# A change to a kernel

A Trainium2 kernel in Tile. Each change is traced through the code before it is run; then its result is given, and at the end why.

## The inputs

The reference program's inputs, by name, type and shape:

~~~text
x: float32 [16, 128, 256]
ctx_2048: float32 [16, 128, 256]
L0_attn_Wq: float32 [256, 2048]
L0_attn_bq: float32 [2048]
L0_attn_Wcmp: float32 [256, 1]
L0_attn_bcmp: float32 [1]
L0_attn_Wk: float32 [256, 128]
L0_attn_bk: float32 [128]
L0_attn_Wv: float32 [256, 128]
L0_attn_bv: float32 [128]
L0_attn_Wlk: float32 [256, 2048]
L0_attn_blk: float32 [2048]
L0_attn_Wlv: float32 [256, 2048]
L0_attn_blv: float32 [2048]
L0_attn_qn_w: float32 [128]
L0_attn_kn_w: float32 [128]
L0_attn_Wo: float32 [2048, 256]
L0_attn_bo: float32 [256]
L0_xattn_Wq: float32 [256, 256]
L0_xattn_bq: float32 [256]
L0_xattn_Wkv: float32 [256, 512]
L0_xattn_bkv: float32 [512]
L0_xattn_Wp: float32 [256, 256]
L0_xattn_bp: float32 [256]
L0_ffn_w_gate_up: float32 [2048, 256]
L0_ffn_w_down: float32 [256, 1024]
L1_attn_Wq: float32 [256, 256]
L1_attn_Wk: float32 [256, 256]
L1_attn_Wv: float32 [256, 256]
L1_attn_Wo: float32 [256, 256]
L1_xattn_context_lens: int32 [1]
L1_xattn_Wq: float32 [256, 256]
L1_xattn_bq: float32 [256]
L1_xattn_gq: float32 [256]
L1_xattn_Wk: float32 [256, 256]
L1_xattn_bk: float32 [256]
L1_xattn_gk: float32 [256]
L1_xattn_Wv: float32 [256, 256]
L1_xattn_bv: float32 [256]
L1_xattn_Wk_img: float32 [256, 256]
L1_xattn_bk_img: float32 [256]
L1_xattn_gk_img: float32 [256]
L1_xattn_Wv_img: float32 [256, 256]
L1_xattn_bv_img: float32 [256]
L1_xattn_Wo: float32 [256, 256]
L1_xattn_bo: float32 [256]
L1_ffn_gate_w: float32 [16, 256]
L1_ffn_w1: float32 [16, 352, 256]
L1_ffn_w2: float32 [16, 256, 176]
L1_ffn_shared_w1: float32 [704, 256]
L1_ffn_shared_w2: float32 [256, 352]
~~~

## The kernel

This version passes the check below. Parts that the changes do not touch are left out, as marked.

~~~python
import math
from contextlib import ExitStack
import numpy as np
import concourse.bass as bass
import concourse.tile as tile
from concourse import mybir
from concourse._compat import with_exitstack
from concourse.masks import make_identity
F32 = mybir.dt.float32
BF16 = mybir.dt.bfloat16
U8 = mybir.dt.uint8
U16 = mybir.dt.uint16
AF = mybir.ActivationFunctionType
ALU = mybir.AluOpType
AX = mybir.AxisListType
PSUM = bass.MemoryType.PSUM
P = 128
HID = 256
NB = 16
NT = NB * P
NG = 4
G = 512
NEG = -1e30
ROUND = 12582912.0
def bc(ap, axis, n):
    a = ap.unsqueeze(axis)
    shape = list(a.shape)
    shape[axis] = n
    return a.to_broadcast(shape)
@with_exitstack
def decoder(ctx: ExitStack, tc: tile.TileContext, w: dict, out: bass.AP):
    nc = tc.nc
    const = ctx.enter_context(tc.tile_pool(name="const", bufs=1))
    stat = ctx.enter_context(tc.tile_pool(name="stat", bufs=4))
    def exp_tables():
        nc.scalar.preload_act_table_set("natural_log_exp_and_others")
    exp_tables()
    xT = [const.tile([P, 2, G], F32, name=f"xT{g}") for g in range(NG)]
    xs = [const.tile([P, HID], F32, name=f"x{t}") for t in range(NB)]
# ... lines 40 to 43 left out
    def xTt(t, k):
        return xT[t // 4][:, k, (t % 4) * P : (t % 4 + 1) * P]
    ident = const.tile([P, P], F32, name="ident")
    make_identity(nc, ident)
    ident16 = const.tile([P, P], BF16, name="ident16")
    nc.vector.tensor_copy(ident16, ident)
    eps5 = const.tile([P, 1], F32, name="eps5")
    nc.gpsimd.memset(eps5, 1e-5)
    eps6 = const.tile([P, 1], F32, name="eps6")
    nc.gpsimd.memset(eps6, 1e-6)
    def load_w(pool, name, engine=None):
        ap = w[name]
        k, n = ap.shape[0] // P, ap.shape[1]
        t = pool.tile([P, k, n], F32, name=f"w_{name}")
        (engine or nc.sync).dma_start(out=t, in_=ap.rearrange("(k p) n -> p k n", p=P))
        return t
    def load_row(pool, ap, name, tag=None, bufs=None):
        n = ap.shape[0]
        kw = {} if tag is None else {"tag": tag, "bufs": bufs}
        t = pool.tile([P, n], F32, name=name, **kw)
        nc.gpsimd.dma_start(out=t, in_=ap.partition_broadcast(P))
        return t
    def rsqrt(dst, src, scale, eps):
        nc.scalar.activation(dst, src, AF.Ln, bias=eps, scale=scale)
        nc.scalar.activation(dst, dst, AF.Exp, scale=-0.5)
    def norm(g, last=False):
        mv = stat.tile([P, 4, 2], F32, tag="ln_mv", name="ln_mv")
        for i in range(4):
            st = stat.tile([P, 6], F32, tag="ln_st", name="ln_st")
            nc.vector.bn_stats(out=st, in_=xs[4 * g + i])
            nc.vector.bn_aggr(out=mv[:, i, :], in_=st)
        rstd = stat.tile([P, 4], F32, tag="ln_rstd", name="ln_rstd")
# ... lines 76 to 83 left out
    def norm_T(g, k, psum, tag):
        pt = psum.tile([P, 4, P], F32, tag=tag, name="ln_pt")
        for i in range(4):
            nc.tensor.transpose(pt[:, i, :], xs[4 * g + i][:, k * P : (k + 1) * P], ident)
        nc.scalar.copy(xT[g][:, k, :], pt.rearrange("p a b -> p (a b)"))
    def layernorm(g, psum, tag, last=False):
        norm(g, last)
        if not last:
            for k in range(2):
                norm_T(g, k, psum, tag)
    def split3(a, parts):
        for n, part in enumerate(parts):
            nc.vector.tensor_copy(part, a)
            if n < 2:
                nc.vector.tensor_tensor(a, a, part, ALU.subtract)
    NH, D = 16, 128
    NC4 = P // 4
    NK = NC4 + P
    with ExitStack() as ph:
        pool = ph.enter_context(tc.tile_pool(name="l0a", bufs=1))
        wk = ph.enter_context(tc.tile_pool(name="l0a_k", bufs=2))
        ps = ph.enter_context(tc.tile_pool(name="l0a_ps", bufs=2, space=PSUM))
        wcmp = pool.tile([P, 2, 1], F32, name="wcmp")
        nc.sync.dma_start(out=wcmp, in_=w["L0_attn_Wcmp"].rearrange("(k p) n -> p k n", p=P))
        rope_t = pool.tile([P, 4, 32], F32, name="rope_t")
# ... lines 109 to 115 left out
        for hg in range(4):
            cols = slice(hg * G, (hg + 1) * G)
            for nm in ("Wlk", "Wq", "Wlv"):
                t = wts[nm, hg] = pool.tile([P, 2, G], F32, name=f"{nm}_{hg}")
                nc.sync.dma_start(
                    out=t, in_=w[f"L0_attn_{nm}"].rearrange("(k p) n -> p k n", p=P)[:, :, cols]
                )
            for nm in ("blk", "bq"):
                bias[nm, hg] = load_row(pool, w[f"L0_attn_{nm}"][cols], f"{nm}_{hg}")
            if hg == 0:
                wk_c = load_w(pool, "L0_attn_Wk")
                wv_c = load_w(pool, "L0_attn_Wv")
            t = wts["Wo", hg] = pool.tile([P, 4, HID], F32, name=f"Wo_{hg}")
            nc.sync.dma_start(out=t, in_=w["L0_attn_Wo"][cols, :].rearrange("(h p) n -> p h n", p=P))
        blv = pool.tile([P, NH], F32, name="blv")
# ... lines 131 to 134 left out
        mask = pool.tile([P, 2, NK], BF16, name="mask")
# ... lines 136 to 147 left out
        gains = pool.tile([P, 64], F32, name="gains")
        nc.vector.tensor_tensor(gains, qn[:, 64:128], kn[:, 64:128], ALU.mult)
        def rope_tables(gain, at, scale, name):
            a = pool.tile([P, 2, 32], F32, name=f"{name}_a")
            b = pool.tile([P, 2, 32], F32, name=f"{name}_b")
            cos, sin = rope_t[:, at, :], rope_t[:, at + 1, :]
            for o, s, wt, k in (
                (a[:, 0, :], cos, gain[:, 0:32], scale),
                (a[:, 1, :], sin, gain[:, 0:32], scale),
                (b[:, 0, :], sin, gain[:, 32:64], -scale),
                (b[:, 1, :], cos, gain[:, 32:64], scale),
            ):
                nc.vector.scalar_tensor_tensor(o, s, k, wt, ALU.mult, ALU.mult)
            return a, b
# ... lines 162 to 165 left out
        def rope(dst, y, tables):
            a, b = tables
            nh = y.shape[1]
            ta = wk.tile([P, 4, 2, 32], F32, tag="rope_a", name="rope_a")
            tb = wk.tile([P, 4, 2, 32], F32, tag="rope_b", name="rope_b")
# ... lines 171 to 179 left out
        entT = pool.tile([P, 2, NB * NC4], F32, name="entT")
        ckT = pool.tile([P, NB * NC4], F32, name="ckT")
        wcmp_b = pool.tile([P, 2, P], F32, name="wcmp_b")
        nc.vector.tensor_copy(wcmp_b, wcmp.to_broadcast([P, 2, P]))
        cvz = [pool.tile([P, 4, D], F32, name=f"cvz{n}") for n in range(3)]
        for t in cvz:
            nc.gpsimd.memset(t, 0.0)
        def entries(g):
            pl = ps.tile([P, NC4 * 4, 4], F32, tag="proj", name="pl")
            for k in range(2):
                nc.tensor.matmul(
                    pl.rearrange("p c r -> p (c r)"), lhsT=wcmp_b[:, k, :], rhs=xT[g][:, k, :], start=k == 0, stop=k == 1
                )
            lg = wk.tile([P, P, 4], F32, tag="big0", name="lg", bufs=1)
            nc.vector.tensor_scalar(lg, pl, bcmp, None, ALU.add)
            mx = wk.tile([P, P], F32, tag="mx0", name="mx0", bufs=1)
            nc.vector.tensor_reduce(mx, lg, AX.X, ALU.max)
            nc.vector.tensor_tensor(lg, lg, bc(mx, 2, 4), ALU.subtract)
            nc.scalar.activation(lg, lg, AF.Exp)
            nc.vector.tensor_reduce(mx, lg, AX.X, ALU.add)
            nc.vector.reciprocal(mx, mx)
            nc.vector.tensor_tensor(lg, lg, bc(mx, 2, 4), ALU.mult)
            for k in range(2):
                we = wk.tile([P, P, 4], F32, tag="big1", name="we", bufs=1)
                nc.gpsimd.tensor_tensor(we, lg, xT[g][:, k, :].rearrange("p (c r) -> p c r", r=4), ALU.mult)
                nc.vector.tensor_reduce(entT[:, k, g * P : (g + 1) * P], we, AX.X, ALU.add)
        def entry_keys(g):
            pk = ps.tile([P, D], F32, tag="proj", name="pk")
            for k in range(2):
                nc.tensor.matmul(
                    pk, lhsT=entT[:, k, g * P : (g + 1) * P], rhs=wk_c[:, k, :], start=k == 0, stop=k == 1
                )
            ck = wk.tile([P, 1, D], F32, tag="ck", name="ck", bufs=1)
            nc.vector.tensor_tensor(ck[:, 0, :], pk, bk_c, ALU.add)
            sq = wk.tile([P, D], F32, tag="cksq", name="cksq", bufs=1)
            ss = stat.tile([P, 1], F32, tag="ckss", name="ckss")
            nc.scalar.activation(sq, ck[:, 0, :], AF.Square, accum_out=ss)
            rs = stat.tile([P, 1], F32, tag="ckrs", name="ckrs")
            rsqrt(rs, ss, 1.0 / D, eps6)
            nc.vector.tensor_scalar(ck, ck, rs, None, ALU.mult)
            rope(ck, ck, rope_c)
            nc.vector.tensor_tensor(ck[:, 0, 64:128], ck[:, 0, 64:128], gains, ALU.mult)
            return ck
        def entry_keysT(g, ck):
            pt = ps.tile([P, P], F32, tag="tp", name="pt0")
            nc.tensor.transpose(pt, ck[:, 0, :], ident)
            nc.scalar.copy(ckT[:, g * P : (g + 1) * P], pt)
        def entry_values(b):
            pv = ps.tile([P, D], F32, tag="tp", name="pv0")
            for k in range(2):
                ent = wk.tile([P, 4, NC4], F32, tag="ent", name="ent")
                nc.gpsimd.tensor_copy(ent, bc(entT[:, k, b * NC4 : (b + 1) * NC4], 1, 4))
                nc.tensor.matmul(
                    pv, lhsT=ent.rearrange("p a b -> p (a b)"), rhs=wv_c[:, k, :], start=k == 0, stop=k == 1
                )
            for h in range(4):
                r = slice(NC4 * h, NC4 * h + NC4)
                nc.vector.tensor_tensor(cvz[b % 3][r, h, :], pv[r], bv_c[r], ALU.add)
        def project(b, hg, nm):
            pp = ps.tile([P, 4, D], F32, tag="proj", name="proj")
            for k in range(2):
                nc.tensor.matmul(
                    pp.rearrange("p h d -> p (h d)"), lhsT=xTt(b, k), rhs=wts[nm, hg][:, k, :], start=k == 0, stop=k == 1
                )
            return pp
        def normed(b, hg, st, nm, bn, n):
            pp = project(b, hg, nm)
            t = st[nm] = wk.tile([P, 4, D], F32, tag=f"raw_{nm}", name=f"raw_{nm}")
            nc.vector.tensor_tensor(t, pp, bias[bn, hg].rearrange("p (h d) -> p h d", h=4), ALU.add)
            sq = wk.tile([P, 4, D], F32, tag="sq", name="sq")
            nc.scalar.activation(sq, t, AF.Square)
            nc.vector.tensor_reduce(st["ss"][:, n, :], sq, AX.X, ALU.add)
            rope(t, t, (rope_k, rope_q)[n])
            if n == 0:
                nc.gpsimd.tensor_tensor(t[:, :, 64:128], t[:, :, 64:128], bc(gains, 1, 4), ALU.mult)
        def norms(st):
            rs = st["rs"] = stat.tile([P, 2, 4], F32, tag="rms_rs", name="rms_rs")
            rsqrt(rs, st["ss"], 1.0 / D, eps6)
            nc.gpsimd.tensor_tensor(st["Wlk"], st["Wlk"], bc(rs[:, 0, :], 2, D), ALU.mult)
        def values(b, hg, st):
            pp = project(b, hg, "Wlv")
            t = st["Wlv"] = wk.tile([P, 4, D], F32, tag="raw_Wlv", name="raw_Wlv", bufs=3)
            nc.scalar.copy(t, pp)
        def transposed(b, st):
            kT = st["kT"] = wk.tile([P, 4, NK], F32, tag="kT", name="kT")
            nc.gpsimd.tensor_copy(kT[:, :, 0:NC4], bc(ckT[:, b * NC4 : (b + 1) * NC4], 1, 4))
            qT = st["qT"] = wk.tile([P, 4, P], F32, tag="qT", name="qT")
            for nm, dst in (("Wlk", kT[:, :, NC4:NK]), ("Wq", qT)):
                pt = ps.tile([P, 4, P], F32, tag="tp", name="tp_qk")
                for h in range(4):
                    nc.tensor.transpose(pt[:, h, :], st[nm][:, h, :], ident)
                nc.scalar.copy(dst, pt)
        def scores(st):
            sc = ps.tile([P, 2, G], F32, tag="sc", name="sc", bufs=1)
            for j in range(2):
                nc.tensor.matmul(
                    sc[:, j, 0 : 2 * NK], lhsT=ident16, rhs=mask.rearrange("p a b -> p (a b)"), start=True, stop=False
                )
                for h in range(2):
                    nc.tensor.matmul(
                        sc[:, j, h * NK : (h + 1) * NK],
                        lhsT=st["qT"][:, 2 * j + h, :],
                        rhs=st["kT"][:, 2 * j + h, :],
                        start=False,
                        stop=h == 1,
                    )
            by_head = sc[:, :, 0 : 2 * NK].rearrange("p j (h k) -> p j h k", h=2)
            rq = st["rs"][:, 1, :]
            pair = rq.rearrange("p (j h) -> p j h", j=2)
            cs = wk.tile([P, 4, NC4], F32, tag="csc", name="csc")
            nc.vector.tensor_tensor(
                cs.rearrange("p (j h) k -> p j h k", j=2), by_head[:, :, :, 0:NC4], bc(pair, 3, NC4), ALU.mult
            )
            nm = stat.tile([P, 4], F32, tag="lm", name="lm")
            nc.vector.tensor_reduce(
                nm.rearrange("p (j h) -> p j h", j=2), by_head[:, :, :, NC4:NK], AX.X, ALU.max, negate=True
            )
            nc.vector.tensor_tensor(nm, nm, rq, ALU.mult)
            sums = stat.tile([P, 2, 4], F32, tag="sums", name="sums")
            pls = st["pls"] = wk.tile([P, 4, P], F32, tag="pls", name="pls")
            for h in range(4):
                nc.scalar.activation(
                    pls[:, h, :],
                    by_head[:, h // 2, h % 2, NC4:NK],
                    AF.Exp,
                    bias=nm[:, h : h + 1],
                    scale=rq[:, h : h + 1],
                    accum_out=sums[:, 1, h : h + 1],
                )
            t8 = stat.tile([P, 4, 8], F32, tag="t8", name="t8")
            rep = wk.tile([P, 4, NC4], F32, tag="crep", name="crep")
            for h in range(4):
                nc.vector.max(out=t8[:, h, :], in_=cs[:, h, :])
                nc.vector.match_replace(
                    out=rep[:, h, :], in_to_replace=t8[:, h, :], in_values=cs[:, h, :], imm_value=-3e38
                )
            m = stat.tile([P, 4], F32, tag="cm", name="cm")
            nc.vector.tensor_scalar_max(m, t8[:, :, 0], NEG * 1e-15)
            nc.vector.tensor_tensor(cs, cs, bc(m, 2, NC4), ALU.subtract)
            nc.scalar.activation(cs, cs, AF.Exp)
            pcs = st["pcs"] = wk.tile([P, 4, NC4], F32, tag="pcs", name="pcs")
            nc.vector.scalar_tensor_tensor(pcs, rep, -2e38, cs, ALU.is_lt, ALU.mult)
            nc.vector.tensor_reduce(sums[:, 0, :], pcs, AX.X, ALU.add)
            nc.vector.tensor_scalar_max(sums, sums, 1e-9)
            nc.vector.reciprocal(sums, sums)
            nc.gpsimd.tensor_tensor(pls, pls, bc(sums[:, 1, :], 2, P), ALU.mult)
            nc.gpsimd.tensor_tensor(pcs, pcs, bc(sums[:, 0, :], 2, NC4), ALU.mult)
        def weightsT(st):
            pt = ps.tile([P, 4, P], F32, tag="tp", name="tp_p")
            for h in range(4):
                nc.tensor.transpose(pt[:, h, :], st["pls"][:, h, :], ident)
            st["plT"] = wk.tile([P, 4, P], F32, tag="plT", name="plT")
            nc.scalar.copy(st["plT"], pt)
            pt = ps.tile([P, P], F32, tag="tp", name="tp_c")
            nc.tensor.transpose(pt, st["pcs"].rearrange("p h c -> p (h c)"), ident)
            st["pcT"] = wk.tile([P, P], F32, tag="pcT", name="pcT")
            nc.vector.tensor_copy(st["pcT"], pt)
        def contexts(b, st):
            pm = ps.tile([P, 4, P], F32, tag="pm", name="pm", bufs=1)
            for h in range(4):
                nc.tensor.matmul(pm[:, h, :], lhsT=st["Wlv"][:, h, :], rhs=st["plT"][:, h, :], start=True, stop=False)
                nc.tensor.matmul(pm[:, h, :], lhsT=cvz[b % 3][:, h, :], rhs=st["pcT"], start=False, stop=True)
            st["mT"] = wk.tile([P, 4, P], F32, tag="mT", name="mT")
            nc.scalar.activation(st["mT"], pm, AF.Copy, scale=0.5)
        outs = {}
        def output(b, hg, st):
            if hg == 0:
                outs[b] = ps.tile([P, HID], F32, tag="po", name="po", bufs=1)
            for h in range(4):
                nc.tensor.matmul(
                    outs[b],
                    lhsT=st["mT"][:, h, :],
                    rhs=wts["Wo", hg][:, h, :],
                    start=hg == 0 and h == 0,
                    stop=hg == 3 and h == 3,
                )
            if hg == 3:
                nc.vector.tensor_tensor(xs[b], xs[b], outs.pop(b), ALU.add)
        def output_bias():
            pb = ps.tile([P, HID], F32, tag="po", name="pb", bufs=1)
            for h in range(NH):
                rep = wk.tile([P, P], F32, tag="blv_b", name="blv_b")
                nc.gpsimd.tensor_copy(rep, blv[:, h : h + 1].to_broadcast([P, P]))
                nc.tensor.matmul(pb, lhsT=rep, rhs=wts["Wo", h // 4][:, h % 4, :], start=h == 0, stop=h == NH - 1)
            nc.vector.scalar_tensor_tensor(bo, pb, 0.5, bo, ALU.mult, ALU.add)
            for t in range(NB):
                nc.gpsimd.tensor_tensor(xs[t], xs[t], bo, ALU.add)
        steps = [(b, hg) for b in range(NB) for hg in range(4)]
        states, cks = {}, {}
        def at(n):
            return (*steps[n], states[n]) if 0 <= n < len(steps) else None
        with tc.manual_schedule(engines={mybir.EngineType.PE}):
            entries(0)
            for n in range(len(steps) + 6):
                if n < len(steps):
                    states[n] = {"ss": stat.tile([P, 2, 4], F32, tag="rms_ss", name="rms_ss")}
                new, before, third, fourth = (at(n - i) for i in range(4))
                if new:
                    normed(*new, "Wlk", "blk", 0)
                if fourth:
                    output(*fourth)
                if n == 6:
                    output_bias()
                if n == 1:
                    entry_keysT(0, cks.pop(0))
                if before:
                    transposed(before[0], before[2])
                if new:
                    normed(*new, "Wq", "bq", 1)
                    norms(new[2])
                if before:
                    scores(before[2])
                if third:
                    weightsT(third[2])
                if new:
                    values(*new)
                if n == 0:
                    cks[0] = entry_keys(0)
                if n % 4 == 1 and n // 4 < NB:
                    entry_values(n // 4)
                g, r = (n + 10) // 16, (n + 10) % 16
                if 1 <= g < NG:
                    if r == 0:
                        entries(g)
                    elif r == 2:
                        cks[g] = entry_keys(g)
                    elif r == 4:
                        entry_keysT(g, cks.pop(g))
                if third:
                    contexts(third[0], third[2])
                if n - 5 >= 0 and (n - 5) % 16 == 15:
                    layernorm((n - 5) // 16, ps, "tp")
                states.pop(n - 3, None)
    with ExitStack() as ph:
        pool = ph.enter_context(tc.tile_pool(name="l0x", bufs=1))
        kT = pool.tile([P, 8, NT], BF16, name="kT")
        vq = pool.tile([P, NB, HID], BF16, name="vq")
        sv = pool.tile([P, 2], F32, name="sv")
        wq = load_w(pool, "L0_xattn_Wq")
        bq = load_row(pool, w["L0_xattn_bq"], "bq_x")
        wp = load_w(pool, "L0_xattn_Wp")
        bp = load_row(pool, w["L0_xattn_bp"], "bp")
        rows3 = [pool.tile([P, 16, 64], BF16, name=f"rows3_{i}") for i in range(4)]
        for t in rows3:
            nc.gpsimd.memset(t, 0.0)
        qz = [pool.tile([P, 2, 8, P], BF16, name=f"qz{i}") for i in range(4)]
        for t in qz:
            nc.gpsimd.memset(t, 0.0)
        def quantised(wk, lhsT, weights, bias, scale, psum, tag):
            pq = psum.tile([P, 16, 16], F32, tag=tag, name="pq")
            for k in range(2):
                nc.tensor.matmul(
                    pq.rearrange("p h d -> p (h d)"), lhsT=lhsT(k), rhs=weights[:, k, :], start=k == 0, stop=k == 1
                )
            a = wk.tile([P, 16, 16], F32, tag="qa", name="qa", bufs=2)
            nc.vector.tensor_tensor(a, pq, bias.rearrange("p (h d) -> p h d", h=16), ALU.add)
            s = stat.tile([P, 16], F32, tag="qs", name="qs")
            nc.vector.tensor_reduce(s, a, AX.X, ALU.max, apply_absolute_value=True)
            nc.vector.tensor_scalar(s, s, scale / 127.0, 1e-8, ALU.mult, ALU.max)
            r = stat.tile([P, 16], F32, tag="qr", name="qr")
            nc.vector.reciprocal(r, s)
            if scale != 1.0:
                nc.vector.tensor_scalar_mul(r, r, scale)
            nc.gpsimd.tensor_tensor(a, a, bc(r, 2, 16), ALU.mult)
            return a, s
        def transposed3(rows, psum, tag):
            pt = psum.tile([P, 8, P], BF16, tag=tag, name="pt3")
            for i in range(8):
                nc.tensor.transpose(pt[:, i, :], rows[:, 2 * i : 2 * i + 2, :].rearrange("p h d -> p (h d)"), ident16)
            return pt
        def query_rows(t, wk, psum, tag):
            a, s = quantised(wk, lambda k: xTt(t, k), wq, bq, 0.25, psum, tag)
            rows = rows3[2 + t % 2]
            nc.vector.tensor_scalar(
                rows[:, :, 0:48].rearrange("p h (r d) -> p h r d", r=3), bc(a, 2, 3), ROUND, ROUND, ALU.add, ALU.subtract
            )
            return rows, s
        def query_cols(t, rows, psum, tag):
            pt = transposed3(rows, psum, tag)
            for hh in range(2):
                half = slice(64 * hh, 64 * hh + 64)
                nc.scalar.copy(qz[t % 4][half, hh], pt[half])
            return qz[t % 4]
        qs = {}
        with tc.tile_pool(name="l0x_1", bufs=1) as p1, tc.tile_pool(name="l0x_p0", bufs=2, space=PSUM) as ps0:
            ctxT = p1.tile([P, 2, NT], F32, name="ctxT")
            for g in range(NG):
                nc.sync.dma_start(out=ctxT[:, :, g * G : (g + 1) * G], in_=ctxT_dram[:, :, g * G : (g + 1) * G])
            wkv = load_w(p1, "L0_xattn_Wkv")
            bkv = load_row(p1, w["L0_xattn_bkv"], "bkv_x")
            bv = p1.tile([P, 2], F32, name="bv_x")
            nc.gpsimd.dma_start(out=bv, in_=w["L0_xattn_bv2"])
            vT = p1.tile([P, 2, NT], F32, name="vT")
            vqT = p1.tile([P, 2, NT], BF16, name="vqT")
            for c in range(2):
                for g in range(NG):
                    pv = ps0.tile([P, G], F32, tag="pv", name="pv")
                    for k in range(2):
                        nc.tensor.matmul(
                            pv,
                            lhsT=wkv[:, k, HID + c * P : HID + (c + 1) * P],
                            rhs=ctxT[:, k, g * G : (g + 1) * G],
                            start=k == 0,
                            stop=k == 1,
                        )
                    nc.scalar.activation(vT[:, c, g * G : (g + 1) * G], pv, AF.Identity, bias=bv[:, c : c + 1])
            nc.vector.tensor_reduce(sv, vT, AX.X, ALU.max, apply_absolute_value=True)
            nc.vector.tensor_scalar(sv, sv, 1.0 / 127.0, 1e-8, ALU.mult, ALU.max)
            rv = stat.tile([P, 2], F32, tag="rv", name="rv")
            nc.vector.reciprocal(rv, sv)
            for c in range(2):
                nc.vector.tensor_scalar(vT[:, c], vT[:, c], rv[:, c : c + 1], ROUND, ALU.mult, ALU.add)
                nc.vector.tensor_scalar(vqT[:, c], vT[:, c], ROUND, None, ALU.subtract)
            for t4 in range(NG):
                pt = ps0.tile([P, 4, 2, P], BF16, tag="pt3", name="ptv")
                for i in range(4):
                    for c in range(2):
                        at = t4 * G + (i // 2) * 2 * P
                        keys = vqT[:, c, at : at + 2 * P].rearrange("p (w j) -> p j w", j=2)
                        nc.tensor.transpose(pt[:, i, c, :], keys[:, i % 2, :], ident16)
                nc.scalar.copy(vq[:, 4 * t4 : 4 * t4 + 4, :].rearrange("p t (c d) -> p t c d", c=2), pt)
            for t in range(2):
                rows, s = query_rows(t, p1, ps0, "pk")
                qs[t] = (query_cols(t, rows, ps0, "pt3"), s)
            for t in range(NB + 1):
                if t < NB:
                    a, s = quantised(
                        p1, lambda k: ctxT[:, k, t * P : (t + 1) * P], wkv[:, :, 0:HID], bkv[:, 0:HID], 1.0, ps0, "pk"
                    )
                    nc.vector.tensor_scalar(a, a, ROUND, ROUND, ALU.add, ALU.subtract)
                    nc.gpsimd.tensor_tensor(a, a, bc(s, 2, 16), ALU.mult)
                    split3(a, [rows3[t % 2][:, :, 16 * i : 16 * i + 16] for i in range(3)])
                if t > 0:
                    pt = transposed3(rows3[(t - 1) % 2], ps0, "pt3")
                    nc.scalar.copy(kT[:, :, (t - 1) * P : t * P], pt)
        for t in range(NB):
            nc.gpsimd.tensor_tensor(xs[t], xs[t], bp, ALU.add)
        for c in range(2):
            nc.vector.tensor_scalar(wp[:, c], wp[:, c], sv[:, c : c + 1], None, ALU.mult)
        wp4 = pool.tile([P, 4, HID], F32, name="wp4")
        nc.gpsimd.memset(wp4, 0.0)
        for h in range(16):
            at = slice(16 * (h % 8), 16 * (h % 8) + 16)
            nc.sync.dma_start(out=wp4[at, 2 * (h // 8) + h % 2, :], in_=wp[at, h // 8, :])
        ln255 = pool.tile([P, 1], F32, name="ln255")
        nc.gpsimd.memset(ln255, math.log(255.0))
        wk = ph.enter_context(tc.tile_pool(name="l0x_k", bufs=2))
        ps = ph.enter_context(tc.tile_pool(name="l0x_ps", bufs=1, space=PSUM))
        groups = {}
        def group(gp):
            ssum = stat.tile([P, 2, 16], F32, tag="ssum", name="ssum", bufs=3)
            ot = wk.tile([P, 2, 2, 2 * P], F32, tag="ot", name="ot")
            groups[gp] = (None, ssum, ot)
        def scores(gp, i, u, half, hh, st):
            qT, sq = qs[2 * gp + u]
            s = ps.tile([P, 2, G], F32, tag="s", name="s", bufs=3)
            for c in range(2):
                at = (2 * half + c) * G
                nc.tensor.matmul(s[:, c, :], lhsT=qT[:, hh, i, :], rhs=kT[:, i, at : at + G], start=True, stop=True)
            nc.vector.tensor_scalar(
                st["e"][hh][:, half, :],
                s.rearrange("p a b -> p (a b)"),
                sq[:, 2 * i + hh : 2 * i + hh + 1],
                None,
                ALU.mult,
                ALU.max,
                accum_out=st["mx"][:, hh, half : half + 1],
            )
        def exponent(st):
            nm = stat.tile([P, 2], F32, tag="snm", name="snm")
            nc.vector.tensor_reduce(nm, st["mx"], AX.X, ALU.max, negate=True)
            st["nm"] = stat.tile([P, 2], F32, tag="snl", name="snl")
            nc.scalar.activation(st["nm"], nm, AF.Identity, bias=ln255)
        def weights8(gp, i, u, hh, st):
            a = wk.tile([P, 2 * G], U16, tag="a", name="a", bufs=5)
            nc.scalar.activation(
                a.bitcast(U8),
                st["e"][hh].rearrange("p a b -> p (a b)"),
                AF.Exp,
                bias=st["nm"][:, hh : hh + 1],
                accum_out=groups[gp][1][:, u, 2 * i + hh : 2 * i + hh + 1],
            )
            at = wk.tile([P, 8, P], U16, tag="at", name="at", bufs=4)
            nc.sync.dma_start_transpose(out=at, in_=a)
            st["at"].append(at)
        def spread(u, hh, st, aT):
            nc.gpsimd.tensor_copy(
                aT[:, :, hh, u * P : (u + 1) * P].rearrange("p (b j) q -> p b j q", j=2),
                st["at"][hh].bitcast(U8).rearrange("p b (q j) -> p b j q", j=2),
            )
        def context(i, chunks, aT, o):
            c = i // 4
            for n in chunks:
                nc.tensor.matmul(
                    o.rearrange("p a b -> p (a b)"),
                    lhsT=vq[:, n, c * P : (c + 1) * P],
                    rhs=aT[:, n].rearrange("p a b -> p (a b)"),
                    start=n == 0,
                    stop=n == NB - 1,
                )
        def sums(gp):
            _, ssum, ot = groups[gp]
            r = stat.tile([P, 2, 16], F32, tag="or", name="or")
            nc.vector.reciprocal(r, ssum)
            rbs = []
            for u in range(2):
                rb = wk.tile([P, 16, 16], F32, tag="rb", name="rb")
                nc.vector.tensor_copy(rb, bc(r[:, u, :], 2, 16))
                rbs.append(rb)
            groups[gp] = (rbs, ssum, ot)
        def divide(gp, u):
            rbs, _, ot = groups[gp]
            pt = ps.tile([P, 2, P], F32, tag="misc", name="pt_r")
            for c in range(2):
                nc.tensor.transpose(pt[:, c, :], rbs[u][:, 8 * c : 8 * c + 8, :].rearrange("p h d -> p (h d)"), ident)
            own = ot[:, :, :, u * P : (u + 1) * P]
            nc.vector.tensor_tensor(own, own, bc(pt, 2, 2), ALU.mult)
        def output(gp, u):
            ot, t = groups[gp][2], 2 * gp + u
            py = ps.tile([P, HID], F32, tag="misc", name="py")
            for c in range(4):
                nc.tensor.matmul(
                    py, lhsT=ot[:, c // 2, c % 2, u * P : (u + 1) * P], rhs=wp4[:, c, :], start=c == 0, stop=c == 3
                )
            nc.vector.tensor_tensor(xs[t], xs[t], py, ALU.add)
        steps = [(gp, i, u) for gp in range(NB // 2) for i in range(8) for u in range(2)]
        states, aTs, os = {}, {}, {}
        turns = {(7, 0): (0, 3), (7, 1): (3, 6), (8, 0): (6, 8), (8, 1): (8, 11), (9, 0): (11, 13), (9, 1): (13, 16)}
        with tc.manual_schedule(engines={mybir.EngineType.PE}):
            rows = {}
            for n in range(len(steps) + 12):
                now = steps[n] if n < len(steps) else None
                if now is not None:
                    if n % 16 == 0:
                        group(n // 16)
                    states[n] = {
                        "e": [wk.tile([P, 2, 2 * G], F32, tag="e", name="e", bufs=4) for _ in range(2)],
                        "mx": stat.tile([P, 2, 2], F32, tag="smx", name="smx"),
                        "at": [],
                    }
                for part in range(2):
                    for hh in range(2):
# ... lines 622 to 625 left out
                        if 0 <= q < len(steps) and turn in turns:
                            gp, i, _ = steps[q]
                            if turn == (7, 0):
                                os[gp, i] = ps.tile([P, 2, 2 * P], F32, tag="o", name="o")
                            o = os[gp, i]
                            context(i, range(*turns[turn]), aTs[gp, i], o)
                            if turn == (9, 1):
                                aTs.pop((gp, i))
                                r = slice(32 * (i % 4), 32 * (i % 4) + 32)
                                nc.scalar.copy(groups[gp][2][r, i // 4], o[r])
# ... lines 636 to 639 left out
                    if 0 <= n - 2 < len(steps):
                        gp, i, u = steps[n - 2]
                        if part == 0 and u == 0:
                            aTs[gp, i] = wk.tile([P, NB, 2, 2 * P], BF16, tag="aT", name="aT")
# ... lines 644 to 647 left out
                if gp > 0:
                    if r in (4, 6):
                        divide(gp - 1, (r - 4) // 2)
                    elif r in (5, 7):
                        output(gp - 1, (r - 5) // 2)
                    if r == 7 and gp % 2 == 0:
                        norm(gp // 2 - 1)
                    elif r in (9, 11) and gp % 2 == 0:
                        norm_T(gp // 2 - 1, (r - 9) // 2, ps, "misc")
                if gp + 1 < NB // 2:
# ... lines 658 to 660 left out
                    elif r in (10, 14):
                        q, sq = rows.pop(t)
                        qs[t] = (query_cols(t, q, ps, "misc"), sq)
                states.pop(n - 2, None)
    with ExitStack() as ph:
        pool = ph.enter_context(tc.tile_pool(name="l0f", bufs=1))
        wk = ph.enter_context(tc.tile_pool(name="l0f_k", bufs=2))
        ps = ph.enter_context(tc.tile_pool(name="l0f_ps", bufs=2, space=PSUM))
        wgu = load_w(pool, "L0_ffn_gu")
        wd = load_w(pool, "L0_ffn_d")
        NI = 1024 // P
        with tc.manual_schedule(engines={mybir.EngineType.Activation}):
            for g in range(NG):
                hT = []
                for i in range(NI):
                    pgu = []
                    for n, tag in enumerate(("gate", "up")):
                        pp = ps.tile([P, G], F32, tag=tag, name=tag)
# ... lines 679 to 682 left out
                    h = wk.tile([P, G], F32, tag="h", name="h", bufs=NI + 4)
# ... lines 684 to 686 left out
                for i4 in range(4):
                    t = 4 * g + i4
                    py = ps.tile([P, HID], F32, tag="py", name="py")
# ... lines 690 to 697 left out
    def own_rows(pool, rows, name):
        d = rows // 4
        m = pool.tile([P, 4], F32, name=name)
        nc.gpsimd.memset(m, 1.0)
        for at in range(0, P, rows):
# ... lines 703 to 713 left out
    def places(pool, d, name):
        n = 32 // d
        m = pool.tile([P, HID // d, n, d], F32, name=name)
        nc.gpsimd.memset(m, 0.0)
        by_place = m.rearrange("p (c r j) q d -> p c r j q d", r=n, j=4)
        for r in range(n):
            for c in range(2):
                nc.gpsimd.memset(by_place[:, c, r, :, r, :], 1.0)
        return m
    def placed(v, own, d, dst):
        nc.gpsimd.tensor_tensor(dst, bc(v.rearrange("p (h d) -> p h d", d=d), 2, 32 // d), own, ALU.mult)
    def masked_keys(wk, kT, own):
        kz = wk.tile([P, 4, P], F32, tag="kz", name="kz", bufs=4)
        nc.gpsimd.tensor_tensor(kz, bc(kT, 1, 4), bc(own, 2, P), ALU.mult)
        return kz
    def attend_scores(wk, psum, qT, kz, blocks, mask):
        sc = psum.tile([P, 2, 4, P], F32, tag="sc", name="sc", bufs=2)
# ... lines 731 to 744 left out
        mx = stat.tile([P, 8], F32, tag="amx", name="amx")
        nc.vector.tensor_reduce(mx, sc, AX.X, ALU.max)
        pr = wk.tile([P, 8, P], F32, tag="pr", name="pr", bufs=4)
# ... lines 748 to 750 left out
    def attend_transpose(wk, psum, pr):
        prT = wk.tile([P, 8, P], F32, tag="prT", name="prT", bufs=4)
        for b in range(2):
            pt = psum.tile([P, 4, P], F32, tag="tp", name="tp", bufs=2)
            for j in range(4):
                nc.tensor.transpose(pt[:, j, :], pr[:, 4 * b + j, :], ident)
            nc.scalar.copy(prT[:, 4 * b : 4 * b + 4, :], pt)
        return prT
    def attend_context(prTs, v, ones, o, head):
        n = v.shape[2]
        for i in range(2):
            for r in range(n):
                for j in range(4):
                    nc.tensor.matmul(
                        o[32 * j : 32 * j + 32, i, :],
                        lhsT=(v[:, head + 4 * r + j] if i == 0 else ones[:, 4 * r]).rearrange("p q d -> p (q d)"),
                        rhs=prTs[r // 2][:, 4 * (r % 2) + j, :],
                        start=r == 0,
                        stop=r == n - 1,
                    )
    def attend_divide(wk, o):
        rs = wk.tile([P, P], F32, tag="ors", name="ors", bufs=2)
        nc.vector.reciprocal(rs, o[:, 1, :])
        oT = wk.tile([P, P], F32, tag="oT", name="oT", bufs=4)
        nc.vector.tensor_tensor(oT, o[:, 0, :], rs, ALU.mult)
        return oT
    def attend_weights(pool, name, d):
        n = 32 // d
        t = pool.tile([P, 2, HID], F32, name=f"z_{name}")
        src = w[name].rearrange("(c r j d) n -> r j d c n", c=2, r=n, j=4)
        for j in range(4):
            for r in range(n):
                at = 32 * j + r * d
                nc.sync.dma_start(out=t[at : at + d], in_=src[r, j])
        return t
    def attend_output(psum, t, oTs, wz):
        py = psum.tile([P, HID], F32, tag="misc", name="py", bufs=1)
        for c, oT in enumerate(oTs):
            nc.tensor.matmul(py, lhsT=oT, rhs=wz[:, c, :], start=c == 0, stop=c == 1)
        nc.vector.tensor_tensor(xs[t], xs[t], py, ALU.add)
    with ExitStack() as ph:
        pool = ph.enter_context(tc.tile_pool(name="l1a", bufs=1))
        wk = ph.enter_context(tc.tile_pool(name="l1a_k", bufs=2))
        ps = ph.enter_context(tc.tile_pool(name="l1a_ps", bufs=1, space=PSUM))
        D1 = 8
        wqk = [load_w(pool, f"L1_attn_{nm}T") for nm in ("Wq", "Wk")]
        wv = load_w(pool, "L1_attn_WvT")
        wz = attend_weights(pool, "L1_attn_WoT", D1)
        own1 = own_rows(pool, 32, "own1")
        ones1 = places(pool, D1, "ones1")
        causal = pool.tile([P, 4, P], BF16, name="causal")
# ... lines 802 to 805 left out
        o2 = ps.tile([P, 2, 2, P], F32, name="o2")
        vs, qkT = {}, {}
        def project_a(g, n, c):
            pp = ps.tile([P, G], F32, tag="misc", name="proj")
            for k in range(2):
                nc.tensor.matmul(
                    pp, lhsT=wqk[n][:, k, c * P : (c + 1) * P], rhs=xT[g][:, k, :], start=k == 0, stop=k == 1
                )
            t = qkT[g, n, c] = wk.tile([P, G], F32, tag=f"qkT{n}{c}", name=f"qkT{n}{c}")
            nc.scalar.activation(t, pp, AF.Copy, scale=1.0 / math.sqrt(D1) if n == 0 else 1.0)
        def values_a(t):
            pp = ps.tile([P, HID], F32, tag="misc", name="proj_v")
            for k in range(2):
                nc.tensor.matmul(pp, lhsT=xTt(t, k), rhs=wv[:, k, :], start=k == 0, stop=k == 1)
            v = wk.tile([P, HID], F32, tag="v", name="v")
            nc.scalar.copy(v, pp)
            vs[t] = wk.tile([P, HID // D1, 4, D1], F32, tag="vz", name="vz", bufs=3)
            placed(v, ones1, D1, vs[t])
        steps = [(t, c, e) for t in range(NB) for c in range(2) for e in range(2)]
        kzs, prs, prTs, oTs = {}, {}, {}, {}
        with tc.manual_schedule(engines={mybir.EngineType.PE}):
# ... lines 827 to 830 left out
            for n in range(len(steps) + 16):
# ... lines 832 to 840 left out
                if 0 <= n - 3 < len(steps):
                    t, c, e = steps[n - 3]
                    if e == 1:
                        attend_context([prTs.pop(n - 4), prTs.pop(n - 3)], vs[t], ones1, o2[:, c], 16 * c)
                        oTs[t, c] = attend_divide(wk, o2[:, c])
                if 0 <= n - 2 < len(steps):
                    prTs[n - 2] = attend_transpose(wk, ps, prs.pop(n - 2))
                t, r = n // 4, n % 4
                if r == 0 and t // 4 + 1 < NG:
                    project_a(t // 4 + 1, t % 4 // 2, t % 2)
                elif r == 1 and t + 1 < NB:
                    values_a(t + 1)
                elif r == 3 and 0 <= t - 1 < NB:
                    attend_output(ps, t - 1, [oTs.pop((t - 1, c)) for c in range(2)], wz)
                    if t % 4 == 0:
                        norm(t // 4 - 1)
                elif r == 2 and t // 4 >= 1 and t % 4 in (1, 2):
                    norm_T(t // 4 - 1, t % 4 - 1, ps, "misc")
    with ExitStack() as ph:
        pool = ph.enter_context(tc.tile_pool(name="l1x", bufs=1))
        wk = ph.enter_context(tc.tile_pool(name="l1x_k", bufs=2))
        ps = ph.enter_context(tc.tile_pool(name="l1x_ps", bufs=1, space=PSUM))
        D2 = 16
        wx = [load_w(pool, f"L1_xattn_{nm}") for nm in ("Wq", "Wk_img")]
        rows = [
            [load_row(pool, w[f"L1_xattn_{nm}"], f"r_{nm}") for nm in pair] for pair in (("bq", "gq"), ("bk_img", "gk_img"))
        ]
        nc.vector.tensor_scalar_mul(rows[0][1], rows[0][1], 0.25)
# ... lines 869 to 876 left out
        o2 = ps.tile([P, 2, 2, P], F32, name="o2")
        ctx, flat, cols, kzs, vs = {}, {}, {}, {}, {}
        def lhs(t, n):
            if n == 0:
                return lambda k: xTt(t, k)
            return lambda k: ctx[t][:, k, :]
        def load_ctx(t):
            ctx[t] = wk.tile([P, 2, P], F32, tag="ctxT", name="ctxT", bufs=4)
            nc.sync.dma_start(out=ctx[t], in_=ctxT_dram[:, :, t * P : (t + 1) * P])
        def normed(t, n):
            bias, gain = rows[n]
            pp = ps.tile([P, HID], F32, tag="misc", name="proj")
            for k in range(2):
                nc.tensor.matmul(pp, lhsT=lhs(t, n)(k), rhs=wx[n][:, k, :], start=k == 0, stop=k == 1)
            a = flat[t, n] = wk.tile([P, HID], F32, tag=f"na{n}", name=f"na{n}", bufs=3)
            nc.vector.tensor_tensor(a, pp, bias, ALU.add)
            sq = wk.tile([P, HID], F32, tag="nsq", name="nsq")
            ss = stat.tile([P, 1], F32, tag="nss", name="nss")
            nc.scalar.activation(sq, a, AF.Square, accum_out=ss)
            rs = stat.tile([P, 1], F32, tag="nrs", name="nrs")
            rsqrt(rs, ss, 1.0 / HID, eps6)
            nc.vector.scalar_tensor_tensor(a, a, rs, gain, ALU.mult, ALU.mult)
        def normedT(t, n):
            a = flat.pop((t, n))
            pt = ps.tile([P, 2, P], F32, tag="tp", name="pt_n", bufs=2)
            for c in range(2):
                nc.tensor.transpose(pt[:, c, :], a[:, c * P : (c + 1) * P], ident)
            aT = cols[t, n] = wk.tile([P, 2, P], F32, tag=f"aT{n}", name=f"aT{n}", bufs=3)
            nc.scalar.copy(aT, pt)
            if n == 1:
                for c in range(2):
                    kzs[t, c] = masked_keys(wk, aT[:, c, :], own2)
        def values_x(t):
            pp = ps.tile([P, HID], F32, tag="misc", name="proj_v")
            for k in range(2):
                nc.tensor.matmul(pp, lhsT=ctx[t][:, k, :], rhs=wv[:, k, :], start=k == 0, stop=k == 1)
            v = wk.tile([P, HID], F32, tag="v", name="v")
            nc.vector.tensor_tensor(v, pp, bv, ALU.add)
            vs[t] = wk.tile([P, HID // D2, 2, D2], F32, tag="vz", name="vz", bufs=5)
            placed(v, ones2, D2, vs[t])
# ... lines 917 to 920 left out
        with tc.manual_schedule(engines={mybir.EngineType.PE}):
            for n in (1, 0):
                for t in range(2):
                    normed(t, n)
            for t in range(2):
                values_x(t)
            for n in range(2):
                normedT(0, n)
            for n in range(len(steps) + 14):
                if n < len(steps):
                    t, c = steps[n]
                    if c == 0 and t + 2 < NB:
                        load_ctx(t + 2)
                    blocks = [slice(64 * b, 64 * b + 64) for b in range(2)]
                    prs[n] = attend_scores(wk, ps, cols[t, 0][:, c, :], kzs.pop((t, c)), blocks, None)
                if 0 <= n - 3 < len(steps):
                    t, c = steps[n - 3]
                    attend_context([prTs.pop(n - 3)], vs[t], ones2, o2[:, c], 8 * c)
                    oTs[t, c] = attend_divide(wk, o2[:, c])
                if 0 <= n - 2 < len(steps):
                    prTs[n - 2] = attend_transpose(wk, ps, prs.pop(n - 2))
                t, r = n // 2, n % 2
                if r == 0:
# ... lines 944 to 946 left out
                    if t + 2 < NB:
                        normed(t + 2, 0)
                        normed(t + 2, 1)
                    if t >= 6 and (t - 6) % 4 == 0 and (t - 6) // 4 < NG:
                        norm_T((t - 6) // 4, 0, ps, "misc")
                        norm_T((t - 6) // 4, 1, ps, "misc")
                else:
                    if t + 2 < NB:
                        values_x(t + 2)
                    if 0 <= t - 2 < NB:
                        attend_output(ps, t - 2, [oTs.pop((t - 2, c)) for c in range(2)], wz)
                        if (t - 2) % 4 == 3:
                            norm((t - 2) // 4)
    with ExitStack() as ph:
        pool = ph.enter_context(tc.tile_pool(name="l1f", bufs=1))
        wk = ph.enter_context(tc.tile_pool(name="l1f_k", bufs=2))
        ps = ph.enter_context(tc.tile_pool(name="l1f_ps", bufs=2, space=PSUM))
        NE, IE, IS = 16, 176, 352
        NR = NE * IE
        NI = NR // P
# ... lines 967 to 971 left out
        wsd = pool.tile([P, 3, HID], F32, name="wsd")
        nc.sync.dma_start(out=wsd[:, 0:2, :], in_=w["L1_ffn_shared_w2T"][0 : 2 * P].rearrange("(k p) n -> p k n", p=P))
        nc.sync.dma_start(out=wsd[0 : IS - 2 * P, 2, :], in_=w["L1_ffn_shared_w2T"][2 * P : IS])
        own = pool.tile([96, NR], BF16, name="own")
# ... lines 976 to 982 left out
        share = pool.tile([96, NT], BF16, name="share")
        cmb3 = [pool.tile([P, 3, 32], BF16, name=f"cmb3_{i}") for i in range(2)]
        for c in cmb3:
            nc.gpsimd.memset(c, 0.0)
        for t in range(NB):
            pl = ps.tile([P, NE], F32, tag="gate", name="pl")
            for k in range(2):
                nc.tensor.matmul(pl, lhsT=xTt(t, k), rhs=wr[:, k, :], start=k == 0, stop=k == 1)
            nm = stat.tile([P, 1], F32, tag="rnm", name="rnm")
            nc.vector.tensor_reduce(nm, pl, AX.X, ALU.max, negate=True)
            pr = wk.tile([P, NE + 2], F32, tag="pr", name="pr")
            nc.vector.memset(pr[:, NE:], -1.0)
            s = stat.tile([P, 1], F32, tag="rsum", name="rsum")
# ... lines 996 to 998 left out
            t8 = stat.tile([P, 8], F32, tag="rt8", name="rt8")
            nc.vector.max(out=t8, in_=pr)
            nc.vector.memset(t8[:, 6:8], -1.0)
            rep = wk.tile([P, NE + 2], F32, tag="rrep", name="rrep")
            nc.vector.match_replace(out=rep, in_to_replace=t8, in_values=pr, imm_value=-2.0)
            cmb = wk.tile([P, NE], F32, tag="cmb", name="cmb")
            nc.vector.scalar_tensor_tensor(cmb, rep[:, 0:NE], -1.5, pr[:, 0:NE], ALU.is_lt, ALU.mult)
            split3(cmb, [cmb3[t % 2][:, part, 0:NE] for part in range(3)])
            pt = ps.tile([96, P], BF16, tag="up", name="pt_r")
            nc.tensor.transpose(pt, cmb3[t % 2].rearrange("p a b -> p (a b)"), ident16)
            nc.vector.tensor_copy(share[:, t * P : (t + 1) * P], pt)
        def gated(g, rows, gate, up, spread=None):
            pgu = []
            for wt, tag in ((gate, "gate"), (up, "up")):
                pp = ps.tile([P, G], F32, tag=tag, name=tag)
# ... lines 1014 to 1016 left out
            h = wk.tile([P, G], F32, tag="h", name="h", bufs=NI + 3 + 3)
            nc.scalar.activation(h[:rows], pgu[0][:rows], AF.Silu)
            nc.vector.tensor_tensor(h[:rows], h[:rows], pgu[1][:rows], ALU.mult)
            if spread is not None:
                psh = ps.tile([P, G], F32, tag="share", name="psh")
# ... lines 1022 to 1024 left out
        for g in range(NG):
# ... lines 1026 to 1033 left out
            for i4 in range(4):
                t = 4 * g + i4
                py = ps.tile([P, HID], F32, tag="py", name="py")
# ... lines 1037 to 1042 left out
_NAMES = [
# ... lines 1044 to 1049 left out
def _rope_tables():
    inv = np.float32(1.0) / np.float32(10000.0) ** (np.arange(32, dtype=np.float32) * np.float32(2.0 / 64))
    tok = np.arange(P, dtype=np.float32)[:, None] * inv[None, :]
    end = (4 * (np.arange(P) % 32) + 3).astype(np.float32)[:, None] * inv[None, :]
    return np.stack([np.cos(tok), np.sin(tok), np.cos(end), np.sin(end)], axis=1).astype(np.float32)
def kernel(**inputs):
# ... lines 1056 to 1066 left out
    arrays["L0_ffn_d"] = a["L0_ffn_w_down"].T
    for n in ("Wq", "Wk", "Wv", "Wo"):
        arrays[f"L1_attn_{n}T"] = a[f"L1_attn_{n}"].T
    w1 = a["L1_ffn_w1"]
# ... lines 1071 to 1079 left out
    for n, v in arrays.items():
        v = np.ascontiguousarray(v)
        feed[f"in_{n}"] = v
        aps[n] = nc.dram_tensor(f"in_{n}", v.shape, mybir.dt.from_np(v.dtype), kind="ExternalInput").ap()
    out = nc.dram_tensor("out", (NT, HID), F32, kind="ExternalOutput").ap()
# ... lines 1085 to 1089 left out
~~~

## The check

Each version is built for the chip and then run in the instruction-level simulator with its race detector on. The run must end, and the outputs must be finite and agree with the reference within bounds. A version can fail by a data race, a semaphore race, a deadlock, NaN or inf, wrong values, a read of memory that it has not written, or a refusal by the build. The simulator fills memory that was never written with NaN and refuses most reads of bytes that still belong to an earlier tile. Tile gives a tile its slot at its first write; tiles of one tag take their slots in the order in which the code first writes them, while other ready work may be reordered; a deadlock over slots is found when the kernel is built. The race detector takes semaphore waits and drains, with what follows from them, as order. Queue order serves between TensorE's matmuls and transposes, except in the row-tile case below; on another engine it does not order a compute instruction's write after an earlier compute instruction's read, whatever the distance. It also counts as data races, when nothing orders them, two engines on one PSUM bank and 32-partition quadrant, reads included; two matmuls from different row tiles of one tiling mode into one bank and quadrant; and two Pool instructions in which different Q7 cores both read or both write the same 16 partitions, the cores being counted from each operand's start partition. A wait on an engine's compute instruction covers its earlier compute instructions. Most reads of SBUF or PSUM bytes last written under another tensor's name are refused, padding included.

## Change 1, to the kernel above

~~~diff
--- before.py
+++ after.py
@@ -377,24 +377,28 @@
                 if new:
                     normed(*new, "Wlk", "blk", 0)
                 if fourth:
-                    output(*fourth)
+                    contexts(fourth[0], fourth[2])
                 if n == 6:
                     output_bias()
                 if n == 1:
+                    cks[0] = entry_keys(0)
+                    normed(*new, "Wq", "bq", 1)
+                    norms(new[2])
+                    values(*new)
                     entry_keysT(0, cks.pop(0))
                 if before:
                     transposed(before[0], before[2])
-                if new:
+                if new and n != 1:
                     normed(*new, "Wq", "bq", 1)
                     norms(new[2])
+                if fourth:
+                    output(*fourth)
                 if before:
                     scores(before[2])
                 if third:
                     weightsT(third[2])
-                if new:
+                if new and n != 1:
                     values(*new)
-                if n == 0:
-                    cks[0] = entry_keys(0)
                 if n % 4 == 1 and n // 4 < NB:
                     entry_values(n // 4)
                 g, r = (n + 10) // 16, (n + 10) % 16
@@ -405,8 +409,6 @@
                         cks[g] = entry_keys(g)
                     elif r == 4:
                         entry_keysT(g, cks.pop(g))
-                if third:
-                    contexts(third[0], third[2])
                 if n - 5 >= 0 and (n - 5) % 16 == 15:
                     layernorm((n - 5) // 16, ps, "tp")
                 states.pop(n - 3, None)
~~~

### Trace

1. The hunks, in diff order.
 - Loop head: `output(*fourth)` becomes `contexts(fourth[0], fourth[2])`. This touches PSUM tag `pm`, `mT`, `plT`, `pcT`, `raw_Wlv` and `cvz`.
 - `n == 1`: `entry_keys(0)`, the `Wq` projection, `norms` and `values` now come before `entry_keysT(0, ...)`. This touches tags `proj`, `ck`, `raw_Wq`, `raw_Wlv` and `rms_rs`.
 - The two later `if new` blocks, for `Wq` with `norms` and for `values`, gain `and n != 1`.
 - `output(*fourth)` now stands after the `Wq` block, and so after `output_bias()`. Both use tag `po`.
 - `entry_keys(0)` at n = 0 is removed.
 - The late `contexts(third...)` is removed.

2. Are the inputs of `contexts` still held one trip later? Step m has `values` at trip m, `weightsT` at m+2 and `contexts` now at m+3.
 - `raw_Wlv` has `bufs=3`. At the head of trip 3 it holds steps 0, 1 and 2. `contexts` of step 0 reads slot 0, and `values` of step 3 takes it later in that trip.
 - `plT` and `pcT` have 2 slots. `weightsT` of step 0 runs at n=2, its `contexts` at the head of n=3, and `weightsT` of step 1 after that. At most one pair is pending.
 - `mT` is written at the head of trip m+3 and read by `output` in the same trip.
 - All of these stay within their slots.

3. `cvz[b % 3]`: `entry_values(b)` runs at n = 4b+1, and the steps of b are consumed at trips 4b+3 to 4b+6. `entry_values(3)` at n=13 rewrites buffer 0, whose last reader for b=0 was at n=6. `states.pop(n - 3, None)` comes at the end of the trip, after both uses of `fourth`. The last step, 63, is handled at n=66, and the loop reaches 69. These indices close.

4. Trip n=1 by hand. `new` is step 1 and `before` is step 0.
 - `entry_keys(0)` reads `entT` columns 0..127, written by `entries(0)` before the loop, and fills the single `ck` slot. `entry_keysT` pops it in the same trip.
 - `raw_Wq` holds step 0 and now step 1, which fits 2 slots, while `transposed` of step 0 follows. `raw_Wlk` already held both.
 - `raw_Wlv` holds two of three. `rms_rs` and `rms_ss` hold two of four.
 - The `proj` tiles (`Wlk`, `pk`, `Wq`, `Wlv`) are each drained by Vector or Scalar work that needs no later PE instruction.
 - `ckT` for g=0 is written before `transposed` reads it.
 - The interior of `rope` is partly left out and is not changed. Nothing fails here.

5. Can `output_bias()` get its PSUM tile at n=6? Before the change, `output(*fourth)` stood ahead of it. At n=6 `fourth` is step 3, which is (b=0, hg=3), so the accumulator was completed, added to `xs[0]` and popped before `pb` was first written.

6. The new order on tag `po` is as follows.
 - n=3: hg=0 executes `outs[b] = ps.tile([P, HID], F32, tag="po", name="po", bufs=1)` and starts the accumulation.
 - n=4 and n=5: hg=1 and hg=2 add to the same tile.
 - n=6: `contexts` of step 3 runs, then `output_bias()`. It asks for `pb = ps.tile([P, HID], F32, tag="po", name="pb", bufs=1)`, whose first matmul is its first write. Only afterwards does `output` of step 3 issue the last four matmuls into `outs[0]`, followed by `nc.vector.tensor_tensor(xs[b], xs[b], outs.pop(b), ALU.add)`.

 The slot of `outs[0]` is released only after all its accessors, including those last matmuls and the Vector add. The first `pb` matmul needs that slot.

7. Could the scheduler lift the hg=3 matmuls over `pb`? The loop runs under `tc.manual_schedule(engines={mybir.EngineType.PE})`, so PE keeps code order and `pb` stands in front. The cycle is: `pb` matmul waits for the release of `outs[0]`; the release waits for the hg=3 matmuls; those stand behind `pb` on PE. Could a second bank break it? `bufs=1` gives one slot. The banks are `proj` 2, `tp` 2, `sc` 2, `pm` 1 and `po` 1, which makes 8; the Trainium skill's PSUM page gives 8 banks of 2 KiB per partition, so none is spare.

8. Remaining places. `pm` with `bufs=1` is drained by the Scalar copy into `mT` each trip. `layernorm(0)` at n=20 follows the `output` of step 15 at n=18. From n=7 on, `po` passes from one b to the next: b=1 opens at n=7, after hg=3 of b=0. Only the bias tile at n=6 breaks the sequence.

9. Weighing: the slot moves of steps 2 to 4 hold. The `po` cycle at n=6 exists on every schedule and is met while slots are assigned, before any simulated value or race. The forecast is a deadlock found when the kernel is built.

Verdict before the run: it deadlocks (chance of passing: 3 in 100).

### Result

The version deadlocked.

~~~text
DeadlockException: Deadlock detected!
Tile blv_b_915 (needed by I-916, InstTensorCopy from kernel.py::362) is waiting for a slot of tag 'blv_b' (without tag= or offset=, a tile's tag is its name) of pool 'l0a_k' (bufs=2); all of that tag's slots are held by blv_b_909, blv_b_912.
Tile kT_1228 (needed by I-1229, InstTensorCopy from kernel.py::265) is waiting for a slot of tag 'kT' (without tag= or offset=, a tile's tag is its name) of pool 'l0a_k' (bufs=2); all of that tag's slots are held by kT_1110, kT_974.
Tile ent_1939 (needed by I-1940, InstTensorCopy from kernel.py::231) is waiting for a slot of tag 'ent' (without tag= or offset=, a tile's tag is its name) of pool 'l0a_k' (bufs=2); all of that tag's slots are held by ent_1455, ent_1458.
Tile pb_908 (needed by I-911, InstMatmult from kernel.py::363) is waiting for a slot of tag 'po' of pool 'l0a_ps' (bufs=1); all of that tag's slots are held by po_577.
If the tiles on a line above must be live at the same time, raise bufs= for their tag or give some of them another tag.
  line 1087, in kernel: with tile.TileContext(nc) as tc:
~~~

## Trying a fix

Steps 6 and 7 found this fault: pb_908 waits for tag po (bufs=1), held by po_577, the tile of outs[0]. The blv_b_915, kT_1228 and ent_1939 waits are downstream. The bias must follow output of step 3, yet precede trip 7, which opens outs[1].

~~~diff
--- before.py
+++ after.py
@@ -379,6 +379,4 @@
                 if fourth:
                     contexts(fourth[0], fourth[2])
-                if n == 6:
-                    output_bias()
                 if n == 1:
                     cks[0] = entry_keys(0)
@@ -394,4 +392,6 @@
                 if fourth:
                     output(*fourth)
+                if n == 6:
+                    output_bias()
                 if before:
                     scores(before[2])
~~~

At n=6 the four hg=3 matmuls now precede pb on PE, and the add into xs[0] needs no later PE work, so the one po slot frees. The sixteen blv_b copies then drain through their matmuls. outs[1] opens at n=7, and layernorm(0) at n=20 still follows the bias. No slot or bank is added. The remaining risk is a hidden fault in the moved contexts or in trip 1, whose slot counts close by hand. Chance of passing: 93 in 100.

The patched version passed the check.

The run confirms that the patched version passes: the slot deadlock is gone and no second fault shows, though the patched version was not run on a chip. The patch cures the fault, adds no more order than the single `po` slot needs, and gives up no part of the change. The moved `contexts` and the trip n=1 reordering passed together; neither was tested alone. The try's sentence that the bias must follow `output` of step 3 and precede trip 7 is stricter than the slot rule: any place where no `outs` tile is open would do for the `po` slot, for example before `outs[0]` opens at n=3, or at n=10 after `output` of step 7, which still comes before `layernorm(0)` at n=20.

## Why change 1 failed

The rule is that a tag with one slot gives it to the next tile only after the last accessor of the open tile, and neither an accessor of the open tile nor work that it waits for may stand behind the next tile's first write on an engine kept in code order. It comes from `bufs=1` and the `manual_schedule` line, together with the message. Before the change, the same single slot was protected by calling `output(*fourth)` ahead of `output_bias()`.

On a chip. The build stops while the instructions are being ordered, so no program exists and nothing reaches a chip.

The trace in hindsight. The forecast before the run was right. Steps 6 and 7 decided it, by setting the open `outs[0]` accumulation from n=3 to n=6 against the first write of `pb`, and then by the fixed PE order. Recounted: `contexts` of step m at trip m+3, step 63 at n=66, the loop ending at 69, `entry_values(3)` at n=13, and banks 2+2+2+1+1 = 8 all agree with the code. Step 4 notes that `rope` is partly left out, but the finding does not rest on it. The pass of the patched version, which keeps the later `contexts` and the n=1 reordering, bears out for the check the slot counts of steps 2 to 4.

To carry over. When a call is moved past another in a loop whose PE order is fixed, list every tag that both use, and check for each trip whether open tiles hold all of its slots, which with `bufs=1` one tile does: no PE instruction that the release of the needed slot depends on may then stand behind the next tile's first write on PE.
